# A change to a kernel

A Trainium2 kernel in raw Bass. Each change is traced through the code before it is run; then its result is given, and at the end why.

## The inputs

From the reference program:

~~~python
kernel_name = 'mk_gnn_resnorm_d2_gnn_r32_482ac2'
~~~

The reference program's inputs, by name, type and shape:

~~~text
x: float32 [3125, 16]
src: int32 [103125]
dst: int32 [103125]
edge_attr_3: float32 [103125, 3]
edge_attr_48: float32 [103125, 48]
edge_type_8: int32 [103125]
L0_gnn_fc0_w1: float32 [48, 48]
L0_gnn_fc0_b1: float32 [48]
L0_gnn_fc0_w2: float32 [48, 320]
L0_gnn_fc0_b2: float32 [320]
L0_gnn_fc1_w1: float32 [48, 48]
L0_gnn_fc1_b1: float32 [48]
L0_gnn_fc1_w2: float32 [48, 320]
L0_gnn_fc1_b2: float32 [320]
L0_gnn_bn0_gs: float32 [16]
L0_gnn_bn0_bs: float32 [16]
L0_gnn_bn0_gv: float32 [4]
L0_gnn_bn1_gs: float32 [16]
L0_gnn_bn1_bs: float32 [16]
L1_gnn_W1: float32 [8, 16, 32]
L1_gnn_root1: float32 [16, 32]
L1_gnn_b1: float32 [32]
L1_gnn_W2: float32 [8, 32, 16]
L1_gnn_root2: float32 [32, 16]
L1_gnn_b2: float32 [16]
~~~

## The kernel

This version passes the check below. Parts that the changes do not touch are left out, as marked.

~~~python
import concourse.bass as bass
from concourse import mybir
from contextlib import ExitStack
NODES, EDGES = 3125, 103125
NS, NV, NREL, HID = 16, 4, 8, 32
FD = 3 * NS
EPS = 1e-5
P = 128
TILE_G = 4
GROUP = TILE_G * P
STEPS = -(-EDGES // (2 * GROUP))
GROUPS = 2 * STEPS
TILES = GROUPS * TILE_G
LO4, LO8, LO16 = 784, 392, 196
NPAD = 4 * LO4
CH = 98
C4, C8, C16 = LO4 // CH, LO8 // CH, LO16 // CH
NQ = NPAD // CH
F1 = NS + 3 * NV + 1
M1 = 4 * F1
FT = NS + 3 * NV + NREL
NW1 = (NS + NV) * NS
H1AT = 64
HROWS = FD + 1
PADS = NPAD - NODES
LOW_ACT = 3
assert STEPS * 2 * GROUP >= EDGES and NODES < NPAD and PADS <= CH
K_IOTA, K_H29, K_H32, K_H16, K_END = 0, LO4, LO4 + M1, LO4 + M1 + P, LO4 + M1 + 2 * P
# ... lines 29 to 31 left out
def gnn_kernel(nc, x, dst, src, typ, attr, vec, w1, fcb, w2a, w2b, bn0, bn1, rw1, rr1, rb1, rw2, rr2, rb2,
               cst16, cst32, out):
    f32, bf16, f16, i32 = mybir.dt.float32, mybir.dt.bfloat16, mybir.dt.float16, mybir.dt.int32
    ALU, ACT, AX = mybir.AluOpType, mybir.ActivationFunctionType, mybir.AxisListType.X
    ds = bass.ds
    hid_d = nc.dram_tensor("hid_d", (GROUPS, HROWS, GROUP), f32, kind="Internal").ap()
    row_d = nc.dram_tensor("row_d", (NPAD, FT), f32, kind="Internal").ap()
    cidx_d = nc.dram_tensor("cidx_d", (P, TILES), i32, kind="Internal").ap()
    y1_d = nc.dram_tensor("y1_d", (NPAD * NREL, HID), f32, kind="Internal").ap()
    y2_d = nc.dram_tensor("y2_d", (NPAD * NREL, NS), f32, kind="Internal").ap()
    ctx = ExitStack()
    with ctx:
        def sb(name, shape, dt=f32):
            return ctx.enter_context(nc.sbuf_tensor(name, shape, dt))
        def sem(name):
            return ctx.enter_context(nc.semaphore(name))
        def sems(name):
            return [sem(f"{name}{b}") for b in range(2)]
        k16, k32 = sb("k16", [P, K_END], f16), sb("k32", [P, Q_END])
        w1_s, fcb_s = sb("w1_s", [P, H1AT + HROWS]), sb("fcb_s", [H1AT + HROWS, 1])
        w2a_s, w2b_s = sb("w2a_s", [H1AT + HROWS, NW1]), sb("w2b_s", [H1AT + HROWS, NW1])
        bn0_s, bn1_s = sb("bn0_s", [M1, 2]), sb("bn1_s", [P, 2])
        rb1_s, rb2_s = sb("rb1_s", [P, 1]), sb("rb2_s", [P, 1])
        rw1_s = sb("rw1_s", [P, 8, NREL * HID])
        rr1_s = sb("rr1_s", [P, 2, 4, HID])
        rw2_s = sb("rw2_s", [P, 4, NREL * NS])
        rr2_s = sb("rr2_s", [P, 2, 8, NS])
        src_i, dst_i, typ_i = sb("src_i", [P, TILES], i32), sb("dst_i", [P, TILES], i32), sb("typ_i", [P, TILES], i32)
        cidx_i = sb("cidx_i", [P, TILES], i32)
        typ_f = sb("typ_f", [P, TILES])
        s_hi4, s_lo4, s_hi8, s_lo8 = (sb(n, [P, TILES]) for n in ("s_hi4", "s_lo4", "s_hi8", "s_lo8"))
        d_hi4, d_lo4, d_hi8, d_lo8 = (sb(n, [P, TILES]) for n in ("d_hi4", "d_lo4", "d_hi8", "d_lo8"))
        d_lo16, d_seg, bit = sb("d_lo16", [P, TILES]), sb("d_seg", [P, TILES]), sb("bit", [P, TILES])
        early = sb("early", [P, TILES * NREL // 2])
        vec_s = early[:, 0:3 * TILES].rearrange("p (t c) -> p t c", c=3)
        tsel = early[:, :].bitcast(bf16).rearrange("p (t r) -> p t r", r=NREL)
        sh = sb("sh", [P, TILES, 3])
        norm = sb("norm", [P, TILES])
        we = sb("we", [P, TILES])
# ... lines 71 to 90 left out
        acc = sb("acc", [P, LO4])
        rec = sb("rec", [P, LO4])
        sq = sb("sq", [P, LO4])
        cdt = sb("cdt", [P, LO16])
        st = sb("st", [P, 8])
        r2 = sb("r2", [CH, NQ, FT])
        xr = sb("xr", [CH, C8, 8 * NS])
        x1 = sb("x1", [CH, C8, 8 * NS])
        x2 = sb("x2", [CH, C8, 8 * NS])
        x1t = sb("x1t", [P, LO8])
        ht = sb("ht", [P, LO4])
        ysb = sb("ysb", [CH, C8 * 8 * NREL * HID])
        lnm, lnv, lnr = sb("lnm", [CH, NQ]), sb("lnv", [CH, NQ]), sb("lnr", [CH, NQ])
        lnd = sb("lnd", [CH, NQ, NS])
        PS = ctx.enter_context(nc.psum_tensor("PS", [P, 8, 512], f32))
        ACC, CNT, HP, WP = 0, 2, 3, 4
        s_small, s_edge, s_x = sem("small_loaded"), sem("edge_arrays_loaded"), sem("x_rows_loaded")
        s_blk, s_zero = sem("block_weights_loaded"), sem("cleared")
        s_ix = [sems(f"index_loaded{n}_") for n in range(4)]
        s_gat = [sems(f"rows_gathered{n}_") for n in range(4)]
# ... lines 111 to 122 left out
        s_pre, s_sqrt, s_rt = sem("edge_arrays_made"), sem("norm_squared"), sem("norm_rooted")
        s_edge_made, s_cidx, s_node, s_pe, s_act = sem("per_edge_ready"), sem("cidx_stored"), sem("node_step"), sem("node_product"), sem("node_root")
        s_tab, s_ysb, s_out = sem("table_stored"), sem("table_rows_made"), sem("out_stored")
        s_go = sem("gather_may_start")
        s_clear, s_dif, s_hold = sem("operands_cleared"), [sem(f"distances_made{n}") for n in range(4)], sem("scalar_may_go")
        def k(col, n, rows_=P):
            return k32[0:rows_, col:col + n]
        HIGH = [(M1, K_H29, s_hi4), (P, K_H16, s_hi8), (P, K_H32, d_hi4), (P, K_H16, d_hi8)]
        LOW = [(s_lo4, LO4), (s_lo8, LO8), (d_lo4, LO4), (d_lo8, LO8)]
        MESSAGE = [F1, NS, HID, NS]
        REDUCTIONS = [5, 1, 1, 1]
        def groups(eng, step):
            step(0, 0)
            step(1, 1)
            with eng.Fori(1, STEPS) as i:
                step(2 * i, 0)
                step(2 * i + 1, 1)
        def pipelined(eng, step):
            step(0, 0)
            step(1, 1)
            with eng.Fori(1, STEPS - 1) as i:
                step(2 * i, 0)
                step(2 * i + 1, 1)
            step(GROUPS - 2, 0)
            step(GROUPS - 1, 1)
        def first(g, n=2):
            return isinstance(g, int) and g < n
        def last_group(g):
            return isinstance(g, int) and g == GROUPS - 1
        def turn(g, b):
            return g // 2 + 1 if isinstance(g, int) else (g - b) // 2 + 1
        block = ctx.enter_context(nc.Block())
        @block.sync
        def _(eng):
            eng.wait_ge(s_clear, 1)
            for t, s in ((k16, cst16), (k32, cst32), (w1_s[0:FD], w1), (fcb_s, fcb), (w2a_s[0:HROWS], w2a),
                         (w2b_s[H1AT:H1AT + HROWS], w2b),
                         (bn0_s, bn0), (bn1_s, bn1), (rb1_s, rb1), (rb2_s, rb2)):
                eng.dma_start(t[:, :], s).then_inc(s_small, 16)
            for t, s in ((src_i, src), (dst_i, dst), (typ_i, typ)):
                eng.dma_start(t[:, :], s).then_inc(s_edge, 16)
            eng.dma_start(vec_s, vec).then_inc(s_edge, 16)
            xv = x.rearrange("(h c p) f -> c p h f", c=C8, p=CH)
            for c in range(C8):
                eng.dma_start(xr[:, c, :].rearrange("p (h f) -> p h f", h=8), xv[c]).then_inc(s_x, 16)
            eng.wait_ge(s_zero, 1)
            for h in range(8):
                eng.dma_start(rw1_s[h * NS:(h + 1) * NS, h, :], rw1).then_inc(s_blk, 16)
                eng.dma_start(rr1_s[h * NS:(h + 1) * NS, h % 2, h // 2, :], rr1).then_inc(s_blk, 16)
                eng.dma_start(rr2_s[(h // 2) * HID:(h // 2 + 1) * HID, h % 2, h, :], rr2).then_inc(s_blk, 16)
            for h in range(4):
                eng.dma_start(rw2_s[h * HID:(h + 1) * HID, h, :], rw2).then_inc(s_blk, 16)
            def load_ix(n, g, b, idx):
                if not first(g):
                    eng.wait_ge(s_gat[n][b], (turn(g, b) - 1) * (16 * TILE_G))
                at = ds(g * TILE_G, TILE_G) if not isinstance(g, int) else slice(g * TILE_G, (g + 1) * TILE_G)
                eng.dma_start(ix[b][:, :], idx[:, at]).then_inc(s_ix[n][b], 16)
            def pass1(g, b):
                load_ix(0, g, b, dst)
                if not first(g):
                    eng.wait_ge(s_hid, g - 1)
                at = ds(g * GROUP, GROUP) if not isinstance(g, int) else slice(g * GROUP, (g + 1) * GROUP)
                eng.dma_start(attr_s[b][0:FD, :], attr[:, at]).then_inc(s_in[0][b], 16)
            groups(eng, pass1)
            for b in range(2):
                eng.wait_ge(s_hst[b], 16 * STEPS)
                eng.wait_ge(s_gat[0][b], 16 * TILE_G * STEPS)
            def pass2(g, b):
                load_ix(1, g, b, dst)
                if not first(g):
                    eng.wait_ge(s_w[1], 2 * (g - 1))
                at = ds(g, 1) if not isinstance(g, int) else slice(g, g + 1)
                eng.dma_start(hid[b][H1AT:H1AT + HROWS, :], hid_d[at, :, :].rearrange("a k n -> k (a n)")).then_inc(s_in[1][b], 16)
            eng.wait_ge(s_w[0], 2 * GROUPS)
            groups(eng, pass2)
            eng.wait_ge(s_pre, 2)
            eng.dma_start(cidx_d, cidx_i[:, :]).then_inc(s_cidx, 16)
            eng.wait_ge(s_cidx, 16)
            for n in (2, 3):
                for b in range(2):
                    eng.wait_ge(s_gat[n - 1][b], 16 * TILE_G * STEPS)
                groups(eng, lambda g, b, n=n: load_ix(n, g, b, cidx_d))
            eng.wait_ge(s_node, NODE_OUT)
            ov = out.rearrange("(h c p) f -> c p h f", c=C8, p=CH)
            for c in range(C8):
                eng.dma_start(ov[c], x2[:, c, :].rearrange("p (h f) -> p h f", h=8)).then_inc(s_out, 16)
            eng.wait_ge(s_out, 16 * C8)
        @block.gpsimd
        def _(eng):
            for t in (w1_s, w2a_s, w2b_s, attr_s[0], attr_s[1]):
                last = eng.memset(t[:, :], 0.0)
            last.then_inc(s_clear, 1)
            for t in (rw1_s, rw2_s):
                eng.memset(t[:, :, :], 0.0)
            for t in (rr1_s, rr2_s):
                last = eng.memset(t[:, :, :, :], 0.0)
            last.then_inc(s_zero, 1)
            eng.wait_ge(s_zero, 1)
            def gather(n, g, b, table, width, used):
                eng.wait_ge(s_ix[n][b], 16 * turn(g, b))
                if not first(g):
                    used(g)
                eng.sem_inc(s_go, 1)
                for u in range(TILE_G):
                    eng.indirect_dma_start(rows[b][:, u * width:(u + 1) * width], None, table,
                                           bass.IndirectOffsetOnAxis(ix[b][:, u:u + 1], 0)).then_inc(s_gat[n][b], 16)
            groups(eng, lambda g, b: gather(0, g, b, x, NS, lambda g: eng.wait_ge(s_prod[0], 2 * (g - 1))))
            eng.wait_ge(s_prod[0], 2 * GROUPS)
            eng.wait_ge(s_tab, 16)
            def used2(g):
                eng.wait_ge(s_z, g - 1)
                eng.wait_ge(s_t, 2 * (g - 1))
                eng.wait_ge(s_u, 2 * (g - 1))
            groups(eng, lambda g, b: gather(1, g, b, row_d, FT, used2))
            used2(GROUPS + 1)
            eng.wait_ge(s_tab, 16 * (1 + C8))
            groups(eng, lambda g, b: gather(2, g, b, y1_d, HID, lambda g: eng.wait_ge(s_red[2], g - 1)))
            eng.wait_ge(s_red[2], GROUPS)
            eng.wait_ge(s_tab, 16 * (1 + C8 + C4))
            groups(eng, lambda g, b: gather(3, g, b, y2_d, NS, lambda g: eng.wait_ge(s_red[3], g - 1)))
        @block.tensor
        def _(eng):
            mm = nc.tensor.matmul
            eng.wait_ge(s_small, 160)
            eng.wait_ge(s_blk, 16 * 28)
            def scatter(n, g, b, cols, lo, halves):
                eng.wait_ge(s_stk[n], g + 1)
                for u in range(TILE_G):
                    for part_ in range(3):
                        for half in range(halves):
                            last = mm(PS[0:cols, ACC + half, 0:LO8], stk[b][:, part_, u * cols:(u + 1) * cols],
                                      low[b][:, u, half * LO8:(half + 1) * LO8], start=False, stop=True,
                                      skip_group_check=True)
                    if n == 0:
                        last = mm(PS[:, CNT, 0:LO16], dseg[b][:, u, :], dlow[b][:, u, :], start=False, stop=True,
                                  skip_group_check=True)
                last.then_inc(s_scat[n], 1)
            def make_hidden(g, b):
                eng.wait_ge(s_in[0][b], 16 * turn(g, b))
                if not (isinstance(g, int) and g == 0):
                    eng.wait_ge(s_relu, g)
                mm(PS[0:H1AT + HROWS, HP, :], w1_s[:, :], attr_s[b][:, :], start=True, stop=True).then_inc(s_hid, 1)
            def make_weights(n, g, w2, ready):
                b_ready, b = ready
                b_ready()
                for h in range(2):
                    if not (isinstance(g, int) and g == 0):
                        eng.wait_ge(s_prod[n], 2 * g - 1 + h)
                    for u in range(2):
                        last = mm(PS[:, WP + 2 * h + u, 0:NW1], hid[b][:, (2 * h + u) * P:(2 * h + u + 1) * P],
                                  w2[:, :], start=True, stop=True)
                    last.then_inc(s_w[n], 1)
            def step1(g, b):
                make_weights(0, g, w2a_s, (lambda: eng.wait_ge(s_relu, g + 1), b))
                if not last_group(g):
                    make_hidden(g + 1, 1 - b)
                if not first(g):
                    scatter(0, g - 2, b, M1, LO4, 2)
            eng.wait_ge(s_node, 1)
            for half in range(2):
                mm(PS[:, ACC + half, 0:LO8], sq[:, 0:P], sq[:, 0:LO8], start=True, stop=True, skip_group_check=True)
            mm(PS[:, CNT, 0:LO16], sq[:, 0:P], sq[:, 0:LO16], start=True, stop=True, skip_group_check=True)
            make_hidden(0, 0)
            pipelined(eng, step1)
            for g in (GROUPS - 2, GROUPS - 1):
                scatter(0, g, g % 2, M1, LO4, 2)
            pe = [0]
            def done(ins):
                pe[0] += 1
                ins.then_inc(s_pe, 1)
            eng.wait_ge(s_node, 3)
            for half in range(2):
                last = mm(PS[0:M1, HP + half, 0:LO8], k(Q_CNT, M1, M1), acc[0:M1, half * LO8:(half + 1) * LO8],
                          start=True, stop=True)
# ... lines 297 to 310 left out
                last = nc.tensor.transpose(PS[0:CH, 2, c * P:(c + 1) * P], cdt[:, c * CH:(c + 1) * CH], k(Q_ID, P))
            done(last)
            eng.wait_ge(s_node, NODE_ROWS1)
            mm(PS[:, ACC, 0:LO8], sq[:, 0:P], sq[:, 0:LO8], start=True, stop=True, skip_group_check=True)
            def step2(g, b):
                make_weights(1, g, w2b_s, (lambda: eng.wait_ge(s_in[1][b], 16 * turn(g, b)), b))
                if not first(g):
                    scatter(1, g - 2, b, P, LO8, 1)
# ... lines 319 to 331 left out
                last = nc.tensor.transpose(PS[:, 3, c * CH:(c + 1) * CH], x1[:, c, :], k(Q_ID, CH, CH))
            done(last)
            eng.wait_ge(s_node, NODE_X1T)
            for half in range(2):
                mm(PS[:, ACC + half, 0:LO8], rr1_s[:, half, :, :].rearrange("p h f -> p (h f)"), x1t[:, :],
                   start=True, stop=True, skip_group_check=True)
            for n in range(4 * C8):
                if n >= 2:
                    eng.wait_ge(s_ysb, n - 1)
                done(mm(PS[0:CH, 4 + n % 2, :], x1t[:, (n // 4) * CH:(n // 4 + 1) * CH],
                        rw1_s[:, 2 * (n % 4):2 * (n % 4) + 2, :].rearrange("p h r -> p (h r)"), start=True, stop=True))
            groups(eng, lambda g, b: scatter(2, g, b, P, LO4, 2))
            eng.wait_ge(s_act, ACT_H)
            for half in range(2):
                mm(PS[:, 2, 0:LO8], rr2_s[:, half, :, :].rearrange("p h f -> p (h f)"),
                   ht[:, half * LO8:(half + 1) * LO8], start=half == 0, stop=half == 1, skip_group_check=True)
            for n in range(C4):
                eng.wait_ge(s_ysb, 4 * C8 + n - 1)
                done(mm(PS[0:CH, 4 + n % 2, :], ht[:, n * CH:(n + 1) * CH], rw2_s[:, :, :].rearrange("p h r -> p (h r)"),
                        start=True, stop=True))
            def scatter4(g, b):
                eng.wait_ge(s_stk[3], g + 1)
                for u in range(TILE_G):
                    for part_ in range(3):
                        last = mm(PS[:, 2, 0:LO8], stk[b][:, part_, u * P:(u + 1) * P], low[b][:, u, 0:LO8],
                                  start=False, stop=True, skip_group_check=True)
                last.then_inc(s_scat[3], 1)
# ... lines 359 to 364 left out
        @block.scalar
        def _(eng):
            act = nc.scalar.activation
            eng.wait_ge(s_sqrt, 1)
            act(norm[:, :], norm[:, :], ACT.Sqrt).then_inc(s_rt, 1)
            eng.wait_ge(s_small, 160)
            def tile(g, u):
                return ds(g * TILE_G + u, 1) if not isinstance(g, int) else slice(g * TILE_G + u, g * TILE_G + u + 1)
            def distances(n, g):
                cols, kcol, hi = HIGH[n]
                if not first(g, 1):
                    eng.wait_ge(s_mask[n], g)
                eng.sem_inc(s_hold, 1)
                for u in range(TILE_G):
                    last = act(dist[:, u * cols:(u + 1) * cols], k16[:, kcol:kcol + cols], ACT.Abs,
                               bias=hi[:, tile(g, u)], scale=-1.0)
                    if n == 0:
                        last = act(ddist[:, u, :], k16[:, K_IOTA:K_IOTA + LO16], ACT.Abs,
                                   bias=d_lo16[:, tile(g, u)], scale=-1.0)
                    if n == 1 and u < LOW_ACT:
                        last = act(ldist[:, u, :], k16[:, K_IOTA:K_IOTA + LO8], ACT.Abs,
                                   bias=s_lo8[:, tile(g, u)], scale=-1.0)
                last.then_inc(s_dif[n], 1)
            def masks(n, g, b):
                cols = HIGH[n][0]
                if not first(g):
                    eng.wait_ge(s_scat[n], g - 1)
                eng.wait_ge(s_dif[n], g + 1)
                if n == 0:
                    act(dlow[b][:, :, :], ddist[:, :, :], ACT.Relu, bias=1.0, scale=-1.0)
                if n == 1:
                    act(low[b][:, 0:LOW_ACT, 0:LO8], ldist[:, :, :], ACT.Relu, bias=1.0, scale=-1.0)
                act(high[b][:, 0:TILE_G * cols], dist[:, 0:TILE_G * cols], ACT.Relu, bias=1.0, scale=-1.0)\
                    .then_inc(s_mask[n], 1)
            def casts(n, g, b):
                w = TILE_G * MESSAGE[n]
                eng.wait_ge(s_red[n], (g + 1) * REDUCTIONS[n])
                if not first(g, 1):
                    eng.wait_ge(s_stk[n], g)
                act(part[:, 0, 0:w], msg[b][:, 0:w], ACT.Copy).then_inc(s_cast0[n], 1)
                eng.wait_ge(s_sub[n], 2 * g + 1)
                act(part[:, 1, 0:w], rest[:, 0:w], ACT.Copy).then_inc(s_cast1[n], 1)
            def behind(n, g, b):
                if not first(g, 1):
                    casts(n, g - 1, 1 - b)
                    masks(n, g - 1, 1 - b)
            def finish(n):
                casts(n, GROUPS - 1, 1)
                masks(n, GROUPS - 1, 1)
            eng.wait_ge(s_edge_made, 1)
            def rectify(g, b):
                eng.wait_ge(s_hid, g + 1)
                if not first(g):
                    eng.wait_ge(s_w[0], 2 * (g - 1))
                    eng.wait_ge(s_hst[b], 16 * (turn(g, b) - 1))
                act(hid[b][:, :], PS[0:H1AT + HROWS, HP, :], ACT.Relu, bias=fcb_s[:, 0:1]).then_inc(s_relu, 1)
            def store_hidden(g, b):
                eng.wait_ge(s_relu, g + 1)
                at = ds(g, 1) if not isinstance(g, int) else slice(g, g + 1)
                eng.dma_start(hid_d[at, :, :].rearrange("a k n -> k (a n)"), hid[b][H1AT:H1AT + HROWS, :])\
                   .then_inc(s_hst[b], 16)
            def pass1(g, b):
                behind(0, g, b)
                if not last_group(g):
                    rectify(g + 1, 1 - b)
                distances(0, g)
                if not last_group(g):
                    store_hidden(g + 1, 1 - b)
# ... lines 433 to 436 left out
            def root(n, value):
                eng.wait_ge(s_node, value)
                act(st[0:n, 3:4], st[0:n, 3:4], ACT.Sqrt).then_inc(s_act, 1)
            root(M1, NODE_VAR1)
            eng.wait_ge(s_node, NODE_ROWS1)
            eng.dma_start(row_d.rearrange("(q p) f -> p q f", p=CH), r2[:, :, :]).then_inc(s_tab, 16)
            def scalars_in(g, b):
                eng.wait_ge(s_gat[1][b], 16 * TILE_G * turn(g, b))
                if not first(g):
                    eng.wait_ge(s_prod[1], 2 * (g - 1))
                rv = rows[b][:, 0:TILE_G * FT].rearrange("p (t f) -> p t f", f=FT)
                act(z[b][:, :, 0:NS], rv[:, :, 0:NS], ACT.Copy).then_inc(s_z, 1)
            def pass2(g, b):
                behind(1, g, b)
                if not last_group(g):
                    scalars_in(g + 1, 1 - b)
                distances(1, g)
            scalars_in(0, 0)
            pipelined(eng, pass2)
            finish(1)
            root(P, NODE_VAR2)
            eng.wait_ge(s_node, NODE_LN1)
            act(lnr[:, :], lnv[:, :], ACT.Sqrt).then_inc(s_act, 1)
            y1v = ysb[:, :].rearrange("p (c n) -> p c n", c=4 * C8)
            yd = y1_d.rearrange("(h c p r) f -> c p h (r f)", h=8, c=C8, p=CH)
            for c in range(C8):
                eng.wait_ge(s_ysb, 4 * (c + 1))
                eng.dma_start(yd[c], ysb[:, c * 8 * NREL * HID:(c + 1) * 8 * NREL * HID]
                              .rearrange("p (h r) -> p h r", h=8)).then_inc(s_tab, 16)
            def relational(n):
                def step(g, b):
                    behind(n, g, b)
                    distances(n, g)
                pipelined(eng, step)
                finish(n)
            relational(2)
            eng.wait_ge(s_scat[2], GROUPS)
            for half in range(2):
                last = act(ht[:, half * LO8:(half + 1) * LO8], PS[:, ACC + half, 0:LO8], ACT.Relu, bias=rb1_s[:, 0:1])
            last.then_inc(s_act, 1)
            yd = y2_d.rearrange("(h c p r) f -> c p h (r f)", h=4, c=C4, p=CH)
            for c in range(C4):
                eng.wait_ge(s_ysb, 4 * C8 + c + 1)
                eng.dma_start(yd[c], ysb[:, c * 512:(c + 1) * 512].rearrange("p (h r) -> p h r", h=4))\
                   .then_inc(s_tab, 16)
            relational(3)
            eng.wait_ge(s_node, NODE_LN2)
            act(lnr[:, :], lnv[:, :], ACT.Sqrt).then_inc(s_act, 1)
            eng.wait_ge(s_tab, 16 * (1 + C8 + C4))
        @block.vector
        def _(eng):
            v = nc.vector
            node = [0]
            def link(ins):
                node[0] += 1
                ins.then_inc(s_node, 1)
                eng.wait_ge(s_node, node[0])
            def at(name, value):
                assert node[0] == value, (name, node[0])
            link(v.memset(sq[:, :], 0.0))
            for b in range(2):
                last = v.memset(msg[b][:, :], 1.0)
            link(last)
            eng.wait_ge(s_edge, 64)
            chain = [0]
            def step(ins):
                chain[0] += 1
                ins.then_inc(s_sqrt, 1)
                eng.wait_ge(s_sqrt, chain[0])
            vf = early[:, 0:3 * TILES]
            shf = sh[:, :, :].rearrange("p t c -> p (t c)")
            v.tensor_tensor(shf, vf, vf, ALU.mult).then_inc(s_rt, 1)
            eng.wait_ge(s_rt, 1)
            v.tensor_reduce(norm[:, :], sh[:, :, :], AX, ALU.add).then_inc(s_sqrt, 1)
            chain[0] += 1
            step(v.tensor_copy(typ_f[:, :], typ_i[:, :]))
            def split(i, hi4, lo4, hi8, lo8):
                step(v.tensor_copy(lo4[:, :], i[:, :]))
                step(v.tensor_scalar(hi4[:, :], lo4[:, :], float(LO4), None, ALU.is_ge))
                for m in (2, 3):
                    step(v.scalar_tensor_tensor(hi4[:, :], lo4[:, :], float(m * LO4), hi4[:, :], ALU.is_ge, ALU.add))
                step(v.scalar_tensor_tensor(lo4[:, :], hi4[:, :], -float(LO4), lo4[:, :], ALU.mult, ALU.add))
                step(v.tensor_scalar(bit[:, :], lo4[:, :], float(LO8), None, ALU.is_ge))
                step(v.scalar_tensor_tensor(hi8[:, :], hi4[:, :], 2.0, bit[:, :], ALU.mult, ALU.add))
                step(v.scalar_tensor_tensor(lo8[:, :], bit[:, :], -float(LO8), lo4[:, :], ALU.mult, ALU.add))
            step(v.tensor_copy(we[:, :], src_i[:, :]))
            step(v.scalar_tensor_tensor(we[:, :], we[:, :], float(NREL), typ_f[:, :], ALU.mult, ALU.add))
            v.tensor_copy(cidx_i[:, :], we[:, :]).then_inc(s_pre, 2)
            split(src_i, s_hi4, s_lo4, s_hi8, s_lo8)
            split(dst_i, d_hi4, d_lo4, d_hi8, d_lo8)
            step(v.tensor_scalar(bit[:, :], d_lo8[:, :], float(LO16), None, ALU.is_ge))
            step(v.scalar_tensor_tensor(d_lo16[:, :], bit[:, :], -float(LO16), d_lo8[:, :], ALU.mult, ALU.add))
            step(v.scalar_tensor_tensor(d_seg[:, :], d_hi8[:, :], 2.0, bit[:, :], ALU.mult, ALU.add))
            step(v.scalar_tensor_tensor(d_seg[:, :], d_seg[:, :], float(NREL), typ_f[:, :], ALU.mult, ALU.add))
            eng.wait_ge(s_rt, 2)
            eng.wait_ge(s_small, 160)
            step(v.tensor_scalar(norm[:, :], norm[:, :], 1e-12, None, ALU.add))
            step(v.reciprocal(norm[:, :], norm[:, :]))
            step(v.tensor_tensor(sh[:, :, :], vec_s, norm[:, :].unsqueeze(2).broadcast_to([P, TILES, 3]), ALU.mult))
            step(v.tensor_scalar(shf, shf, 3.0 ** 0.5, None, ALU.mult))
            step(v.tensor_tensor(tsel, k16[:, K_IOTA:K_IOTA + NREL].unsqueeze(1).broadcast_to([P, TILES, NREL]),
                                 typ_f[:, :].unsqueeze(2).broadcast_to([P, TILES, NREL]), ALU.is_equal))
            v.memset(lnm[:, :], 0.0).then_inc(s_edge_made, 1)
            eng.wait_ge(s_small, 160)
            eng.wait_ge(s_pre, 2)
            def tile(g, u):
                return ds(g * TILE_G + u, 1) if not isinstance(g, int) else slice(g * TILE_G + u, g * TILE_G + u + 1)
            def tiles(g):
                return ds(g * TILE_G, TILE_G) if not isinstance(g, int) else slice(g * TILE_G, (g + 1) * TILE_G)
            def first_rest(n, g, b):
                w = TILE_G * MESSAGE[n]
                eng.wait_ge(s_cast0[n], g + 1)
                v.tensor_tensor(rest[:, 0:w], msg[b][:, 0:w], part[:, 0, 0:w], ALU.subtract).then_inc(s_sub[n], 1)
# ... lines 550 to 575 left out
            def finish(n):
                first_rest(n, GROUPS - 1, 1)
                second_rest(n, GROUPS - 1, 1)
                stack(n, GROUPS - 1, 1)
            def products(n, g, h, x_in, nj, ni):
                eng.wait_ge(s_w[n], 2 * g + 1 + h)
                v.tensor_tensor(prod[:, h, :].rearrange("p (t j i) -> p t j i", t=2, j=nj),
                                PS[:, WP + 2 * h:WP + 2 * h + 2, 0:NW1].rearrange("p t (j i) -> p t j i", j=nj),
                                x_in[:, 2 * h:2 * h + 2, :].unsqueeze(2).broadcast_to([P, 2, nj, ni]),
                                ALU.mult).then_inc(s_prod[n], 1)
# ... lines 586 to 620 left out
                def clear_pads():
                    link(v.tensor_scalar(acc[0:n, width - PADS:width], acc[0:n, width - PADS:width],
                                         k(pad_col, 1, n), None, ALU.mult))
# ... lines 624 to 653 left out
            r2c = r2[:, :, FT - NREL:FT].rearrange("p (h c) f -> p c h f", h=16)
            for c in range(C16):
                link(v.tensor_copy(r2c[:, c], PS[0:CH, 2, c * P:(c + 1) * P].rearrange("p (h f) -> p h f", h=16)))
            link(v.tensor_scalar(shf, shf, 3.0 ** -0.5, None, ALU.mult))
            link(v.tensor_copy(rec[:, 0:LO8], PS[:, 7, 0:LO8]))
            link(v.memset(sq[:, :], 0.0))
            at("rows1", NODE_ROWS1)
            def gathered2(g, b):
                eng.wait_ge(s_gat[1][b], 16 * TILE_G * turn(g, b))
                rv = rows[b][:, 0:TILE_G * FT].rearrange("p (t f) -> p t f", f=FT)
                v.tensor_tensor(uvec[:, :, :, :], rv[:, :, NS:NS + 3 * NV].rearrange("p t (j c) -> p t j c", c=3),
                                sh[:, tiles(g), :].unsqueeze(2).broadcast_to([P, TILE_G, NV, 3]), ALU.mult).then_inc(s_u, 1)
                v.tensor_tensor(tval[:, :, :], tsel[:, tiles(g), :], rv[:, :, FT - NREL:FT], ALU.mult).then_inc(s_t, 1)
                eng.wait_ge(s_u, 2 * g + 1)
                v.tensor_reduce(z[b][:, :, NS:NS + NV], uvec[:, :, :, :], AX, ALU.add).then_inc(s_u, 1)
                eng.wait_ge(s_t, 2 * g + 1)
                v.tensor_reduce(we[:, tiles(g)], tval[:, :, :], AX, ALU.add).then_inc(s_t, 1)
# ... lines 671 to 722 left out
            at("x1", NODE_X1)
            eng.wait_ge(s_pe, 9)
            link(v.tensor_copy(x1t[:, :], PS[:, 3, 0:LO8]))
            at("x1t", NODE_X1T)
            y1v = ysb[:, :].rearrange("p (n m) -> p n m", m=512)
            for n in range(4 * C8):
                eng.wait_ge(s_pe, 10 + n)
                v.tensor_copy(y1v[:, n, :], PS[0:CH, 4 + n % 2, :]).then_inc(s_ysb, 1)
            def relational(n):
                f = MESSAGE[n]
                def step(g, b):
                    eng.wait_ge(s_gat[n][b], 16 * TILE_G * turn(g, b))
                    v.tensor_tensor(msg[b][:, 0:TILE_G * f].rearrange("p (t f) -> p t f", f=f),
                                    rows[b][:, 0:TILE_G * f].rearrange("p (t f) -> p t f", f=f),
                                    we[:, tiles(g)].unsqueeze(2).broadcast_to([P, TILE_G, f]), ALU.mult).then_inc(s_red[n], 1)
                    if not first(g, 1):
                        first_rest(n, g - 1, 1 - b)
                        second_rest(n, g - 1, 1 - b)
                        stack(n, g - 1, 1 - b)
                groups(eng, step)
                finish(n)
            relational(2)
            eng.wait_ge(s_tab, 16 * (1 + C8))
            for n in range(C4):
                eng.wait_ge(s_pe, 10 + 4 * C8 + n)
                v.tensor_copy(y1v[:, n, :], PS[0:CH, 4 + n % 2, :]).then_inc(s_ysb, 1)
            relational(3)
            eng.wait_ge(s_scat[3], GROUPS)
            link(v.tensor_scalar(acc[:, 0:LO8], PS[:, 2, 0:LO8], rb2_s[:, 0:1], None, ALU.add))
# ... lines 752 to 759 left out
NODE_SQ1 = NODE_SUM1 + 5
NODE_VAR1 = NODE_SQ1 + 1
NODE_BN1 = NODE_VAR1 + 3
NODE_ROWS1 = NODE_BN1 + C4 + C16 + 3
NODE_SUM2 = NODE_ROWS1 + 3
NODE_SQ2 = NODE_SUM2 + 5
NODE_VAR2 = NODE_SQ2 + 1
# ... lines 767 to 772 left out
NODE_OUT = NODE_LN2 + 2
ACT_H = 4
PE_OUT = 9 + 4 * C8 + C4 + 1
# ... lines 776 to 795 left out
def kernel(**inputs):
# ... lines 797 to 801 left out
    def edges(v, fill):
        full = np.full((slots,) + v.shape[1:], fill, v.dtype)
        full[:EDGES] = v
        return np.ascontiguousarray(full.reshape((TILES, P) + v.shape[1:]).swapaxes(0, 1))
# ... lines 806 to 809 left out
    w1 = np.zeros((FD, H1AT + HROWS), np.float32)
    fcb = np.zeros((H1AT + HROWS, 1), np.float32)
# ... lines 812 to 823 left out
    bn0 = np.zeros((4, F1, 2), np.float32)
    bn0[:, :NS, 0], bn0[:, :NS, 1] = a["L0_gnn_bn0_gs"], a["L0_gnn_bn0_bs"]
    bn0[:, NS:F1 - 1, 0] = np.repeat(a["L0_gnn_bn0_gv"], 3)
    bn1 = np.tile(np.stack([a["L0_gnn_bn1_gs"], a["L0_gnn_bn1_bs"]], 1), (8, 1))
    c16, c32 = _constants(np)
    arrays = {
# ... lines 830 to 833 left out
        "rr1": a["L1_gnn_root1"], "rb1": np.tile(a["L1_gnn_b1"], 4)[:, None],
        "rw2": np.ascontiguousarray(a["L1_gnn_W2"].transpose(1, 0, 2).reshape(HID, NREL * NS)),
        "rr2": a["L1_gnn_root2"], "rb2": np.tile(a["L1_gnn_b2"], 8)[:, None], "cst16": c16, "cst32": c32,
# ... lines 837 to 839 left out
    args = [nc.dram_tensor(n, v.shape, mybir.dt.from_np(v.dtype), kind="ExternalInput").ap() for n, v in arrays.items()]
    out = nc.dram_tensor("out", (NPAD, NS), mybir.dt.float32, kind="ExternalOutput").ap()
# ... lines 842 to 845 left out
~~~

## The check

Each version is built for the chip and then run in the instruction-level simulator with its race detector on. The run must end, and the outputs must be finite and agree with the reference within bounds. A version can fail by a data race, a semaphore race, a deadlock, NaN or inf, wrong values, a read of memory that it has not written, or a refusal by the build. The simulator fills memory that was never written with NaN and refuses most reads of bytes that still belong to an earlier tile. The race detector takes semaphore waits and drains, with what follows from them, as order. Queue order serves between TensorE's matmuls and transposes, except in the row-tile case below; on another engine it does not order a compute instruction's write after an earlier compute instruction's read, whatever the distance. It also counts as data races, when nothing orders them, two engines on one PSUM bank and 32-partition quadrant, reads included; two matmuls from different row tiles of one tiling mode into one bank and quadrant; and two Pool instructions in which different Q7 cores both read or both write the same 16 partitions, the cores being counted from each operand's start partition. A wait on an engine's compute instruction covers its earlier compute instructions. Most reads of SBUF or PSUM bytes last written under another tensor's name are refused, padding included.

## Change 1, to the kernel above

~~~diff
--- before.py
+++ after.py
@@ -16,6 +16,7 @@
 CH = 98
 C4, C8, C16 = LO4 // CH, LO8 // CH, LO16 // CH
 NQ = NPAD // CH
+Y1_EACH = 2 * C8
 F1 = NS + 3 * NV + 1
 M1 = 4 * F1
 FT = NS + 3 * NV + NREL
@@ -91,6 +92,7 @@
         acc = sb("acc", [P, LO4])
         rec = sb("rec", [P, LO4])
         sq = sb("sq", [P, LO4])
+        zeros = sb("zeros", [P, LO8], bf16)
         cdt = sb("cdt", [P, LO16])
         st = sb("st", [P, 8])
         r2 = sb("r2", [CH, NQ, FT])
@@ -124,6 +126,7 @@
         s_edge_made, s_cidx, s_node, s_pe, s_act = sem("per_edge_ready"), sem("cidx_stored"), sem("node_step"), sem("node_product"), sem("node_root")
         s_tab, s_ysb, s_out = sem("table_stored"), sem("table_rows_made"), sem("out_stored")
         s_go = sem("gather_may_start")
+        s_late, s_yact, s_rest = sem("late_loaded"), sem("odd_table_rows_made"), sem("second_pass_arrays")
         s_clear, s_dif, s_hold = sem("operands_cleared"), [sem(f"distances_made{n}") for n in range(4)], sem("scalar_may_go")
         def k(col, n, rows_=P):
             return k32[0:rows_, col:col + n]
@@ -154,24 +157,26 @@
         block = ctx.enter_context(nc.Block())
         @block.sync
         def _(eng):
+            eng.dma_start(vec_s, vec).then_inc(s_edge, 16)
+            for t, s in ((typ_i, typ), (src_i, src), (dst_i, dst)):
+                eng.dma_start(t[:, :], s).then_inc(s_edge, 16)
             eng.wait_ge(s_clear, 1)
-            for t, s in ((k16, cst16), (k32, cst32), (w1_s[0:FD], w1), (fcb_s, fcb), (w2a_s[0:HROWS], w2a),
-                         (w2b_s[H1AT:H1AT + HROWS], w2b),
-                         (bn0_s, bn0), (bn1_s, bn1), (rb1_s, rb1), (rb2_s, rb2)):
+            for t, s in ((k16, cst16), (w1_s[0:FD], w1), (fcb_s, fcb), (w2a_s[0:HROWS], w2a),
+                         (w2b_s[H1AT:H1AT + HROWS], w2b)):
                 eng.dma_start(t[:, :], s).then_inc(s_small, 16)
-            for t, s in ((src_i, src), (dst_i, dst), (typ_i, typ)):
-                eng.dma_start(t[:, :], s).then_inc(s_edge, 16)
-            eng.dma_start(vec_s, vec).then_inc(s_edge, 16)
-            xv = x.rearrange("(h c p) f -> c p h f", c=C8, p=CH)
-            for c in range(C8):
-                eng.dma_start(xr[:, c, :].rearrange("p (h f) -> p h f", h=8), xv[c]).then_inc(s_x, 16)
-            eng.wait_ge(s_zero, 1)
-            for h in range(8):
-                eng.dma_start(rw1_s[h * NS:(h + 1) * NS, h, :], rw1).then_inc(s_blk, 16)
-                eng.dma_start(rr1_s[h * NS:(h + 1) * NS, h % 2, h // 2, :], rr1).then_inc(s_blk, 16)
-                eng.dma_start(rr2_s[(h // 2) * HID:(h // 2 + 1) * HID, h % 2, h, :], rr2).then_inc(s_blk, 16)
-            for h in range(4):
-                eng.dma_start(rw2_s[h * HID:(h + 1) * HID, h, :], rw2).then_inc(s_blk, 16)
+            def load_late():
+                for t, s in ((k32, cst32), (bn0_s, bn0), (bn1_s, bn1), (rb1_s, rb1), (rb2_s, rb2)):
+                    eng.dma_start(t[:, :], s).then_inc(s_late, 16)
+                xv = x.rearrange("(h c p) f -> c p h f", c=C8, p=CH)
+                for c in range(C8):
+                    eng.dma_start(xr[:, c, :].rearrange("p (h f) -> p h f", h=8), xv[c]).then_inc(s_x, 16)
+                eng.wait_ge(s_zero, 1)
+                for h in range(8):
+                    eng.dma_start(rw1_s[h * NS:(h + 1) * NS, h, :], rw1).then_inc(s_blk, 16)
+                    eng.dma_start(rr1_s[h * NS:(h + 1) * NS, h % 2, h // 2, :], rr1).then_inc(s_blk, 16)
+                    eng.dma_start(rr2_s[(h // 2) * HID:(h // 2 + 1) * HID, h % 2, h, :], rr2).then_inc(s_blk, 16)
+                for h in range(4):
+                    eng.dma_start(rw2_s[h * HID:(h + 1) * HID, h, :], rw2).then_inc(s_blk, 16)
             def load_ix(n, g, b, idx):
                 if not first(g):
                     eng.wait_ge(s_gat[n][b], (turn(g, b) - 1) * (16 * TILE_G))
@@ -184,6 +189,7 @@
                 at = ds(g * GROUP, GROUP) if not isinstance(g, int) else slice(g * GROUP, (g + 1) * GROUP)
                 eng.dma_start(attr_s[b][0:FD, :], attr[:, at]).then_inc(s_in[0][b], 16)
             groups(eng, pass1)
+            load_late()
             for b in range(2):
                 eng.wait_ge(s_hst[b], 16 * STEPS)
                 eng.wait_ge(s_gat[0][b], 16 * TILE_G * STEPS)
@@ -195,13 +201,28 @@
                 eng.dma_start(hid[b][H1AT:H1AT + HROWS, :], hid_d[at, :, :].rearrange("a k n -> k (a n)")).then_inc(s_in[1][b], 16)
             eng.wait_ge(s_w[0], 2 * GROUPS)
             groups(eng, pass2)
-            eng.wait_ge(s_pre, 2)
+            eng.wait_ge(s_pre, 1)
             eng.dma_start(cidx_d, cidx_i[:, :]).then_inc(s_cidx, 16)
             eng.wait_ge(s_cidx, 16)
-            for n in (2, 3):
-                for b in range(2):
-                    eng.wait_ge(s_gat[n - 1][b], 16 * TILE_G * STEPS)
-                groups(eng, lambda g, b, n=n: load_ix(n, g, b, cidx_d))
+            for b in range(2):
+                eng.wait_ge(s_gat[1][b], 16 * TILE_G * STEPS)
+            yd = y1_d.rearrange("(h c p r) f -> c p h (r f)", h=8, c=C8, p=CH)
+            for c in range(C8):
+                eng.wait_ge(s_ysb, 2 * (c + 1))
+                eng.wait_ge(s_yact, 2 * (c + 1))
+                eng.dma_start(yd[c], ysb[:, c * 8 * NREL * HID:(c + 1) * 8 * NREL * HID]
+                              .rearrange("p (h r) -> p h r", h=8)).then_inc(s_tab, 16)
+            groups(eng, lambda g, b: load_ix(2, g, b, cidx_d))
+            for b in range(2):
+                eng.wait_ge(s_gat[2][b], 16 * TILE_G * STEPS)
+            yd = y2_d.rearrange("(h c p r) f -> c p h (r f)", h=4, c=C4, p=CH)
+            for c in range(C4):
+                even, odd = Y1_EACH + c // 2 + 1, Y1_EACH + (c + 1) // 2
+                eng.wait_ge(s_ysb, even)
+                eng.wait_ge(s_yact, odd)
+                eng.dma_start(yd[c], ysb[:, c * 512:(c + 1) * 512].rearrange("p (h r) -> p h r", h=4))\
+                   .then_inc(s_tab, 16)
+            groups(eng, lambda g, b: load_ix(3, g, b, cidx_d))
             eng.wait_ge(s_node, NODE_OUT)
             ov = out.rearrange("(h c p) f -> c p h f", c=C8, p=CH)
             for c in range(C8):
@@ -243,8 +264,7 @@
         @block.tensor
         def _(eng):
             mm = nc.tensor.matmul
-            eng.wait_ge(s_small, 160)
-            eng.wait_ge(s_blk, 16 * 28)
+            eng.wait_ge(s_small, 80)
             def scatter(n, g, b, cols, lo, halves):
                 eng.wait_ge(s_stk[n], g + 1)
                 for u in range(TILE_G):
@@ -280,8 +300,8 @@
                     scatter(0, g - 2, b, M1, LO4, 2)
             eng.wait_ge(s_node, 1)
             for half in range(2):
-                mm(PS[:, ACC + half, 0:LO8], sq[:, 0:P], sq[:, 0:LO8], start=True, stop=True, skip_group_check=True)
-            mm(PS[:, CNT, 0:LO16], sq[:, 0:P], sq[:, 0:LO16], start=True, stop=True, skip_group_check=True)
+                mm(PS[:, ACC + half, 0:LO8], zeros[:, 0:P], zeros[:, 0:LO8], start=True, stop=True, skip_group_check=True)
+            mm(PS[:, CNT, 0:LO16], zeros[:, 0:P], zeros[:, 0:LO16], start=True, stop=True, skip_group_check=True)
             make_hidden(0, 0)
             pipelined(eng, step1)
             for g in (GROUPS - 2, GROUPS - 1):
@@ -290,6 +310,7 @@
             def done(ins):
                 pe[0] += 1
                 ins.then_inc(s_pe, 1)
+            eng.wait_ge(s_late, 80)
             eng.wait_ge(s_node, 3)
             for half in range(2):
                 last = mm(PS[0:M1, HP + half, 0:LO8], k(Q_CNT, M1, M1), acc[0:M1, half * LO8:(half + 1) * LO8],
@@ -311,7 +332,7 @@
                 last = nc.tensor.transpose(PS[0:CH, 2, c * P:(c + 1) * P], cdt[:, c * CH:(c + 1) * CH], k(Q_ID, P))
             done(last)
             eng.wait_ge(s_node, NODE_ROWS1)
-            mm(PS[:, ACC, 0:LO8], sq[:, 0:P], sq[:, 0:LO8], start=True, stop=True, skip_group_check=True)
+            mm(PS[:, ACC, 0:LO8], zeros[:, 0:P], zeros[:, 0:LO8], start=True, stop=True, skip_group_check=True)
             def step2(g, b):
                 make_weights(1, g, w2b_s, (lambda: eng.wait_ge(s_in[1][b], 16 * turn(g, b)), b))
                 if not first(g):
@@ -332,13 +353,14 @@
                 last = nc.tensor.transpose(PS[:, 3, c * CH:(c + 1) * CH], x1[:, c, :], k(Q_ID, CH, CH))
             done(last)
             eng.wait_ge(s_node, NODE_X1T)
+            eng.wait_ge(s_blk, 16 * 28)
             for half in range(2):
                 mm(PS[:, ACC + half, 0:LO8], rr1_s[:, half, :, :].rearrange("p h f -> p (h f)"), x1t[:, :],
                    start=True, stop=True, skip_group_check=True)
             for n in range(4 * C8):
-                if n >= 2:
-                    eng.wait_ge(s_ysb, n - 1)
-                done(mm(PS[0:CH, 4 + n % 2, :], x1t[:, (n // 4) * CH:(n // 4 + 1) * CH],
+                if n >= 4:
+                    eng.wait_ge(s_yact if n % 2 else s_ysb, n // 2 - 1)
+                done(mm(PS[0:CH, 4 + n % 4, :], x1t[:, (n // 4) * CH:(n // 4 + 1) * CH],
                         rw1_s[:, 2 * (n % 4):2 * (n % 4) + 2, :].rearrange("p h r -> p (h r)"), start=True, stop=True))
             groups(eng, lambda g, b: scatter(2, g, b, P, LO4, 2))
             eng.wait_ge(s_act, ACT_H)
@@ -346,8 +368,8 @@
                 mm(PS[:, 2, 0:LO8], rr2_s[:, half, :, :].rearrange("p h f -> p (h f)"),
                    ht[:, half * LO8:(half + 1) * LO8], start=half == 0, stop=half == 1, skip_group_check=True)
             for n in range(C4):
-                eng.wait_ge(s_ysb, 4 * C8 + n - 1)
-                done(mm(PS[0:CH, 4 + n % 2, :], ht[:, n * CH:(n + 1) * CH], rw2_s[:, :, :].rearrange("p h r -> p (h r)"),
+                eng.wait_ge(s_yact if n % 2 else s_ysb, Y1_EACH + n // 2 - 1)
+                done(mm(PS[0:CH, 4 + n % 4, :], ht[:, n * CH:(n + 1) * CH], rw2_s[:, :, :].rearrange("p h r -> p (h r)"),
                         start=True, stop=True))
             def scatter4(g, b):
                 eng.wait_ge(s_stk[3], g + 1)
@@ -365,9 +387,12 @@
         @block.scalar
         def _(eng):
             act = nc.scalar.activation
-            eng.wait_ge(s_sqrt, 1)
+            shf = sh[:, :, :].rearrange("p t c -> p (t c)")
+            eng.wait_ge(s_edge, 64)
+            act(shf, early[:, 0:3 * TILES], ACT.Square).then_inc(s_rt, 1)
+            eng.wait_ge(s_sqrt, 2)
             act(norm[:, :], norm[:, :], ACT.Sqrt).then_inc(s_rt, 1)
-            eng.wait_ge(s_small, 160)
+            eng.wait_ge(s_small, 80)
             def tile(g, u):
                 return ds(g * TILE_G + u, 1) if not isinstance(g, int) else slice(g * TILE_G + u, g * TILE_G + u + 1)
             def distances(n, g):
@@ -412,6 +437,7 @@
                 casts(n, GROUPS - 1, 1)
                 masks(n, GROUPS - 1, 1)
             eng.wait_ge(s_edge_made, 1)
+            act(shf, shf, ACT.Copy, scale=3.0 ** 0.5).then_inc(s_rt, 1)
             def rectify(g, b):
                 eng.wait_ge(s_hid, g + 1)
                 if not first(g):
@@ -438,6 +464,7 @@
                 eng.wait_ge(s_node, value)
                 act(st[0:n, 3:4], st[0:n, 3:4], ACT.Sqrt).then_inc(s_act, 1)
             root(M1, NODE_VAR1)
+            act(shf, shf, ACT.Copy, scale=3.0 ** -0.5).then_inc(s_rt, 1)
             eng.wait_ge(s_node, NODE_ROWS1)
             eng.dma_start(row_d.rearrange("(q p) f -> p q f", p=CH), r2[:, :, :]).then_inc(s_tab, 16)
             def scalars_in(g, b):
@@ -452,17 +479,18 @@
                     scalars_in(g + 1, 1 - b)
                 distances(1, g)
             scalars_in(0, 0)
+            eng.wait_ge(s_rest, 1)
             pipelined(eng, pass2)
             finish(1)
             root(P, NODE_VAR2)
             eng.wait_ge(s_node, NODE_LN1)
             act(lnr[:, :], lnv[:, :], ACT.Sqrt).then_inc(s_act, 1)
-            y1v = ysb[:, :].rearrange("p (c n) -> p c n", c=4 * C8)
-            yd = y1_d.rearrange("(h c p r) f -> c p h (r f)", h=8, c=C8, p=CH)
-            for c in range(C8):
-                eng.wait_ge(s_ysb, 4 * (c + 1))
-                eng.dma_start(yd[c], ysb[:, c * 8 * NREL * HID:(c + 1) * 8 * NREL * HID]
-                              .rearrange("p (h r) -> p h r", h=8)).then_inc(s_tab, 16)
+            y1v = ysb[:, :].rearrange("p (n m) -> p n m", m=512)
+            def odd_rows(count, before):
+                for n in range(1, count, 2):
+                    eng.wait_ge(s_pe, before + n + 1)
+                    act(y1v[:, n, :], PS[0:CH, 4 + n % 4, :], ACT.Copy).then_inc(s_yact, 1)
+            odd_rows(4 * C8, 9)
             def relational(n):
                 def step(g, b):
                     behind(n, g, b)
@@ -474,11 +502,8 @@
             for half in range(2):
                 last = act(ht[:, half * LO8:(half + 1) * LO8], PS[:, ACC + half, 0:LO8], ACT.Relu, bias=rb1_s[:, 0:1])
             last.then_inc(s_act, 1)
-            yd = y2_d.rearrange("(h c p r) f -> c p h (r f)", h=4, c=C4, p=CH)
-            for c in range(C4):
-                eng.wait_ge(s_ysb, 4 * C8 + c + 1)
-                eng.dma_start(yd[c], ysb[:, c * 512:(c + 1) * 512].rearrange("p (h r) -> p h r", h=4))\
-                   .then_inc(s_tab, 16)
+            eng.wait_ge(s_tab, 16 * (1 + C8))
+            odd_rows(C4, 9 + 4 * C8)
             relational(3)
             eng.wait_ge(s_node, NODE_LN2)
             act(lnr[:, :], lnv[:, :], ACT.Sqrt).then_inc(s_act, 1)
@@ -493,7 +518,7 @@
                 eng.wait_ge(s_node, node[0])
             def at(name, value):
                 assert node[0] == value, (name, node[0])
-            link(v.memset(sq[:, :], 0.0))
+            link(v.memset(zeros[:, :], 0.0))
             for b in range(2):
                 last = v.memset(msg[b][:, :], 1.0)
             link(last)
@@ -503,42 +528,43 @@
                 chain[0] += 1
                 ins.then_inc(s_sqrt, 1)
                 eng.wait_ge(s_sqrt, chain[0])
-            vf = early[:, 0:3 * TILES]
-            shf = sh[:, :, :].rearrange("p t c -> p (t c)")
-            v.tensor_tensor(shf, vf, vf, ALU.mult).then_inc(s_rt, 1)
+            step(v.tensor_copy(typ_f[:, :], typ_i[:, :]))
             eng.wait_ge(s_rt, 1)
-            v.tensor_reduce(norm[:, :], sh[:, :, :], AX, ALU.add).then_inc(s_sqrt, 1)
-            chain[0] += 1
-            step(v.tensor_copy(typ_f[:, :], typ_i[:, :]))
-            def split(i, hi4, lo4, hi8, lo8):
+            step(v.tensor_reduce(norm[:, :], sh[:, :, :], AX, ALU.add))
+            def split4(i, hi4, lo4):
                 step(v.tensor_copy(lo4[:, :], i[:, :]))
                 step(v.tensor_scalar(hi4[:, :], lo4[:, :], float(LO4), None, ALU.is_ge))
                 for m in (2, 3):
                     step(v.scalar_tensor_tensor(hi4[:, :], lo4[:, :], float(m * LO4), hi4[:, :], ALU.is_ge, ALU.add))
                 step(v.scalar_tensor_tensor(lo4[:, :], hi4[:, :], -float(LO4), lo4[:, :], ALU.mult, ALU.add))
+            def split8(hi4, lo4, hi8, lo8):
                 step(v.tensor_scalar(bit[:, :], lo4[:, :], float(LO8), None, ALU.is_ge))
                 step(v.scalar_tensor_tensor(hi8[:, :], hi4[:, :], 2.0, bit[:, :], ALU.mult, ALU.add))
                 step(v.scalar_tensor_tensor(lo8[:, :], bit[:, :], -float(LO8), lo4[:, :], ALU.mult, ALU.add))
-            step(v.tensor_copy(we[:, :], src_i[:, :]))
-            step(v.scalar_tensor_tensor(we[:, :], we[:, :], float(NREL), typ_f[:, :], ALU.mult, ALU.add))
-            v.tensor_copy(cidx_i[:, :], we[:, :]).then_inc(s_pre, 2)
-            split(src_i, s_hi4, s_lo4, s_hi8, s_lo8)
-            split(dst_i, d_hi4, d_lo4, d_hi8, d_lo8)
+            split4(src_i, s_hi4, s_lo4)
+            eng.wait_ge(s_rt, 2)
+            step(v.tensor_scalar(norm[:, :], norm[:, :], 1e-12, None, ALU.add))
+            step(v.reciprocal(norm[:, :], norm[:, :]))
+            step(v.tensor_tensor(sh[:, :, :], vec_s, norm[:, :].unsqueeze(2).broadcast_to([P, TILES, 3]), ALU.mult))
+            split4(dst_i, d_hi4, d_lo4)
+            split8(d_hi4, d_lo4, d_hi8, d_lo8)
             step(v.tensor_scalar(bit[:, :], d_lo8[:, :], float(LO16), None, ALU.is_ge))
             step(v.scalar_tensor_tensor(d_lo16[:, :], bit[:, :], -float(LO16), d_lo8[:, :], ALU.mult, ALU.add))
             step(v.scalar_tensor_tensor(d_seg[:, :], d_hi8[:, :], 2.0, bit[:, :], ALU.mult, ALU.add))
-            step(v.scalar_tensor_tensor(d_seg[:, :], d_seg[:, :], float(NREL), typ_f[:, :], ALU.mult, ALU.add))
-            eng.wait_ge(s_rt, 2)
-            eng.wait_ge(s_small, 160)
-            step(v.tensor_scalar(norm[:, :], norm[:, :], 1e-12, None, ALU.add))
-            step(v.reciprocal(norm[:, :], norm[:, :]))
-            step(v.tensor_tensor(sh[:, :, :], vec_s, norm[:, :].unsqueeze(2).broadcast_to([P, TILES, 3]), ALU.mult))
-            step(v.tensor_scalar(shf, shf, 3.0 ** 0.5, None, ALU.mult))
-            step(v.tensor_tensor(tsel, k16[:, K_IOTA:K_IOTA + NREL].unsqueeze(1).broadcast_to([P, TILES, NREL]),
-                                 typ_f[:, :].unsqueeze(2).broadcast_to([P, TILES, NREL]), ALU.is_equal))
-            v.memset(lnm[:, :], 0.0).then_inc(s_edge_made, 1)
-            eng.wait_ge(s_small, 160)
-            eng.wait_ge(s_pre, 2)
+            v.scalar_tensor_tensor(d_seg[:, :], d_seg[:, :], float(NREL), typ_f[:, :], ALU.mult, ALU.add)\
+             .then_inc(s_edge_made, 1)
+            eng.wait_ge(s_edge_made, 1)
+            def later_arrays():
+                split8(s_hi4, s_lo4, s_hi8, s_lo8)
+                v.tensor_tensor(tsel, k16[:, K_IOTA:K_IOTA + NREL].unsqueeze(1).broadcast_to([P, TILES, NREL]),
+                                typ_f[:, :].unsqueeze(2).broadcast_to([P, TILES, NREL]), ALU.is_equal)\
+                 .then_inc(s_rest, 1)
+                step(v.tensor_copy(bit[:, :], src_i[:, :]))
+                step(v.scalar_tensor_tensor(bit[:, :], bit[:, :], float(NREL), typ_f[:, :], ALU.mult, ALU.add))
+                v.tensor_copy(cidx_i[:, :], bit[:, :]).then_inc(s_pre, 1)
+                eng.wait_ge(s_rest, 1)
+            eng.wait_ge(s_small, 80)
+            eng.wait_ge(s_rt, 3)
             def tile(g, u):
                 return ds(g * TILE_G + u, 1) if not isinstance(g, int) else slice(g * TILE_G + u, g * TILE_G + u + 1)
             def tiles(g):
@@ -654,10 +680,10 @@
             r2c = r2[:, :, FT - NREL:FT].rearrange("p (h c) f -> p c h f", h=16)
             for c in range(C16):
                 link(v.tensor_copy(r2c[:, c], PS[0:CH, 2, c * P:(c + 1) * P].rearrange("p (h f) -> p h f", h=16)))
-            link(v.tensor_scalar(shf, shf, 3.0 ** -0.5, None, ALU.mult))
             link(v.tensor_copy(rec[:, 0:LO8], PS[:, 7, 0:LO8]))
-            link(v.memset(sq[:, :], 0.0))
             at("rows1", NODE_ROWS1)
+            later_arrays()
+            eng.wait_ge(s_rt, 4)
             def gathered2(g, b):
                 eng.wait_ge(s_gat[1][b], 16 * TILE_G * turn(g, b))
                 rv = rows[b][:, 0:TILE_G * FT].rearrange("p (t f) -> p t f", f=FT)
@@ -725,9 +751,9 @@
             link(v.tensor_copy(x1t[:, :], PS[:, 3, 0:LO8]))
             at("x1t", NODE_X1T)
             y1v = ysb[:, :].rearrange("p (n m) -> p n m", m=512)
-            for n in range(4 * C8):
+            for n in range(0, 4 * C8, 2):
                 eng.wait_ge(s_pe, 10 + n)
-                v.tensor_copy(y1v[:, n, :], PS[0:CH, 4 + n % 2, :]).then_inc(s_ysb, 1)
+                v.tensor_copy(y1v[:, n, :], PS[0:CH, 4 + n % 4, :]).then_inc(s_ysb, 1)
             def relational(n):
                 f = MESSAGE[n]
                 def step(g, b):
@@ -743,9 +769,9 @@
                 finish(n)
             relational(2)
             eng.wait_ge(s_tab, 16 * (1 + C8))
-            for n in range(C4):
+            for n in range(0, C4, 2):
                 eng.wait_ge(s_pe, 10 + 4 * C8 + n)
-                v.tensor_copy(y1v[:, n, :], PS[0:CH, 4 + n % 2, :]).then_inc(s_ysb, 1)
+                v.tensor_copy(y1v[:, n, :], PS[0:CH, 4 + n % 4, :]).then_inc(s_ysb, 1)
             relational(3)
             eng.wait_ge(s_scat[3], GROUPS)
             link(v.tensor_scalar(acc[:, 0:LO8], PS[:, 2, 0:LO8], rb2_s[:, 0:1], None, ALU.add))
@@ -760,7 +786,7 @@
 NODE_SQ1 = NODE_SUM1 + 5
 NODE_VAR1 = NODE_SQ1 + 1
 NODE_BN1 = NODE_VAR1 + 3
-NODE_ROWS1 = NODE_BN1 + C4 + C16 + 3
+NODE_ROWS1 = NODE_BN1 + C4 + C16 + 1
 NODE_SUM2 = NODE_ROWS1 + 3
 NODE_SQ2 = NODE_SUM2 + 5
 NODE_VAR2 = NODE_SQ2 + 1
~~~

### Trace

1. Hunks in order.
 - `Y1_EACH = 2 * C8`; new `zeros` [P, LO8] bf16; new semaphores `s_late`, `s_yact`, `s_rest`.
 - Sync: edge arrays load before `s_clear`; `s_small` shrinks to five DMAs; `load_late()` (k32, bn0, bn1, rb1, rb2, x rows, block weights) moves after pass 1; the `y1_d` and `y2_d` stores move here from the scalar queue; `s_pre` wait becomes 1.
 - Tensor: waits 80; zero matmuls read `zeros`; `s_late` and `s_blk` waits come later; products rotate over four banks.
 - Scalar: squares `early` into `sh`, scales `sh` twice, waits `s_rest`, copies odd table rows.
 - Vector: reordered preparation, `later_arrays()`, even rows only; two links removed and `NODE_ROWS1` lowered by 2.

2. Constants: STEPS = 101, GROUPS = 202, TILES = 808; C4 = 8, C8 = 4, C16 = 2; Y1_EACH = 8. `early` has 808*8/2 = 3232 fp32 columns, which covers 3*808 = 2424 for `vec_s`. `zeros` adds 784 bytes per partition; the total cannot be formed.

3. Early loads. Does any of them race with the Pool memsets? Those touch `w1_s, w2a_s, w2b_s, attr_s` and, later, the block weights; the four early loads fill `early`, `typ_i`, `src_i`, `dst_i`. They are disjoint. `s_edge` totals 4*16 = 64, and both consumers wait for 64, the full count. The w1, w2a and w2b loads still follow `eng.wait_ge(s_clear, 1)`.

4. `s_small`: k16, w1, fcb, w2a, w2b give 5*16 = 80. Tensor, scalar and vector each wait 80. The scalar's `k16` and `fcb_s` reads are after its wait. The vector's `tsel` read of `k16` sits in `later_arrays()`, called after its wait for 80.

5. Norm chain. Scalar Square increments `s_rt` to 1. Vector `typ_f` copy takes `s_sqrt` to 1, then waits `s_rt` 1, and the reduce takes `s_sqrt` to 2. Scalar waits 2, so the reduce has ended, and Sqrt sets `s_rt` to 2. Vector does `split4(src)` meanwhile, which does not touch `norm`, then waits 2 before the add. Each later operation goes through `step`. The vector rewrite of `sh` follows its own finished reduce. No cycle.

6. Scaling `sh`. `s_edge_made` is set by the last d_seg instruction, after the `step` that completed `sh`. Scalar waits for it and scales: `s_rt` 3. Vector waits 3 before pass 1. The second scaling is after `root(M1, NODE_VAR1)`: does it overwrite `sh` while pass 1 still reads it? The pass 1 readers are vector compute instructions before the node links, and a wait on an engine's compute instruction covers its earlier compute instructions. Vector waits `s_rt` 4 before `gathered2`. All four increments come from scalar, ordered by the waits between them. Copy with a scale is func(scale*in+bias) by the Trainium skill's ScalarE page, so the factors 3**0.5 and 3**-0.5 apply.

7. `later_arrays`. Which pass needs s_hi8 and s_lo8? `HIGH[1]`, `LOW[1]`: pass 2 only; pass 1 uses s_hi4, s_lo4 and d_lo16, d_seg, all ready by `s_edge_made`. Passes 2 and 3 of `HIGH` use d_hi4 and d_hi8, also ready. Scalar waits `s_rest` 1 before `pipelined(eng, pass2)`; the split8 results precede that instruction. `scalars_in(0, 0)` before the wait reads only `rows`. `tsel` overwrites `early`: scalar's Square is covered by `s_rt` 1 and the vector read by `step`. `cidx_i` is built from `bit`, whose former readers were stepped; sync waits `s_pre` 1, and that copy is the sole increment. Using `bit` leaves `we` to be first written in `gathered2`. The removed memset of `lnm` only carried a semaphore; its later filling lies in layer_norm, left out.

8. Zeros. `link(v.memset(zeros...))` is node 1, and tensor waits 1. Both operands are bf16, output fp32, stationary width 128, moving 392 or 196: legal. At `NODE_ROWS1` the matmul into bank 0 reads the same array, never rewritten. `sq` is no longer cleared; its remaining uses lie in batch_norm, left out, and no printed read of it remains. Removed links: the sh scaling and the sq memset, so 3 becomes 1, which matches the constant; the rec copy is still linked.

9. Late loads. `s_late` is 5*16 = 80; tensor waits 80 before its first k32 read. Does vector read bn0 or k32 without a wait? Its printed read is `clear_pads`, which writes `acc`, the operand of tensor's Q_CNT product after node 3. A write to `acc` there must follow that product's `s_pe`, which follows the `s_late` wait; bn0 is used with the normalisation that needs the product. The exact batch_norm order is left out, so this carries some doubt. rb1 on scalar follows `s_scat[2]`, rb2 follows `s_scat[3]`: both after tensor's wait. `s_x` has its own semaphore; its waiting line is left out.

10. Block weights: (8*3+4)*16 = 448 = 16*28; tensor waits this before rr1, and every rr1, rw1, rr2, rw2 use is later. The memset zeros precede through `s_zero`, sync and the DMAs. `load_late` needs only `s_zero`, so sync is not stuck.

11. Four product banks. y1 has 16 products in banks 4 to 7. For n = 4, wait `s_ysb` 1 (n = 0 read); n = 5, `s_yact` 1 (n = 1); n = 10, `s_ysb` 4 (n = 6 is the fourth even); n = 15, `s_yact` 6 (n = 11 is the sixth odd). y2: n = 0 waits `s_ysb` 7, which is n = 12 in bank 4; n = 1 waits `s_yact` 7, n = 13; n = 3 waits 8, n = 15; n = 4 waits `s_ysb` 9, y2's n = 0. All exact. Vector reads banks 4 and 6, scalar 5 and 7, so no shared bank. Earlier pass 2 readers of banks 6 and 7 precede `NODE_X1T`.

12. `s_pe`: product n is number 10+n. Scalar waits `before + n + 1` = 10+n for y1, and 26+n for y2, as vector does with `10 + 4 * C8 + n`. Correct.

13. Stores. y1 chunk c takes n = 4c..4c+3: two even, two odd, waits 2(c+1) each. y2: c = 0 waits 9 and 8; c = 1 waits 9 and 9; c = 6 waits 12 and 11; c = 7 waits 12 and 12. Each covers product c. Rewriting `ysb`: vector and scalar both wait `s_tab` 16*5 = 80 first.

14. Can a y2 increment satisfy a wait meant for y1 on `s_tab`? y2 stores follow `s_gat[2]` complete, and those gathers follow gpsimd's wait for 80. So 80 is reached by row_d and y1 before any y2 increment. Likewise y1 stores follow `s_gat[1]` complete, after the wait for 16. No ambiguity.

15. Deadlock. Sync holds `load_ix(2)` until y1 stores are issued; those need tensor, vector and scalar rows, none of which needs pass 3 indices. Holding `load_ix(3)` for y2: tensor needs `s_act` 4 (root, root, LN root, ht), then products alternate with vector and scalar copies, both reached after their relational(2). `cidx_d` is stored and waited before its load. Progress holds throughout.

16. Forecast: no fault follows from the printed lines. The riskiest new access is the unguarded vector use of late-loaded constants, closed through `eng.wait_ge(s_late, 80)` on tensor and `s_pe`; the left-out batch_norm and `sq` uses leave some residue. The version should pass.

Verdict before the run: it passes the check (chance of passing: 85 in 100).

### Result

The version passed the check.

## Why change 1 passed

A near version failed with a data race:

~~~text
RaceCondition: Single-core race (core 0)
READ(s_hi8) without proper synchronization with prior op WRITE(s_hi8) which is DVE instruction #4095, but this READ is only synchronized with DVE instructions through #4093.
Prior Instruction I-2482 : DVE TensorScalarPtr wait:S[norm_squared]>=22 out=[dt.float32@s_hi8_set:[[808, 128], [1, 808]]] in=[dt.float32@s_hi4_set:[[808, 128], [1, 808]], 2, dt.float32@bit_set:[[808, 128], [1, 808]]] op0=AluOpType.mult reverse0=False op1=AluOpType.add reverse1=False apply_transpose=False is_tensor_scalar_addr=False is_scalar_tensor_tensor=True is_tensor_tensor_scan=False negate_second_output=False  update:S[norm_squared]++1
[cut]
~~~

From that version to this one:

~~~diff
--- before.py
+++ after.py
@@ -480,4 +480,5 @@
                 distances(1, g)
             scalars_in(0, 0)
+            eng.wait_ge(s_rest, 1)
             pipelined(eng, pass2)
             finish(1)
~~~

The easiest place to break was `s_hi8` and `s_lo8`. In the kernel before the change, `split(src_i, ...)` made them ahead of `s_edge_made`, which the scalar engine awaited. Now `split8(s_hi4, s_lo4, s_hi8, s_lo8)` runs in `later_arrays()`, after `at("rows1", NODE_ROWS1)`. The scalar engine's earlier waits, on `NODE_ROWS1` and on the gather that depends on it, reach no further than the last rows1 link.

`eng.wait_ge(s_rest, 1)` before `pipelined(eng, pass2)` closes the gap. The only increment is on `tsel`, issued after every `split8` result was awaited by `step`, so the wait covers those writes.

The near version lacks just that line. Its message says the read is ordered through DVE #4093 while the write of `s_hi8` is #4095. That fits the rows1 link, the `bit` comparison, then `hi8`. The write's wait, `norm_squared` >= 22, agrees: 21 steps before `later_arrays()`, then the `bit` step. The reader is cut from the message; likely it is `bias=hi[:, tile(g, u)]` in the scalar engine's `distances(1, g)`.

The deciding rule comes from the check as stated and from the message: between instructions on different engines, only waits, drains and what follows from them give order. The Trainium skill likewise has engines synchronising only through semaphores.

On a chip. No chip run of this version is shown, and a pass in the simulator leaves that open.

The trace in hindsight. Step 7 decided it: it placed `s_hi8` and `s_lo8` in pass 2 only and closed their move with `s_rest`, the line the near version lacks. Step 16 named the late-loaded constants as the riskiest access; the near run points at `s_hi8` instead. Steps 8 and 9 rested partly on left-out lines: the uses of `sq` in batch_norm, and the claim that vector writes follow tensor's `s_late` wait through `s_pe`. Step 7 also left the filling of `lnm` to layer_norm. The pass settles these doubts for the check, as it does the space total that step 2 could not form.

To carry over. When array preparation is moved past the semaphore that used to announce it, list every reader and find, before its first read, a wait (or, on the same engine, an explicit drain) that covers the moved writes, such as a wait on the increment of the last of them or of a later compute instruction of the writing engine.
